# Four stacked attention layers with feed-forward blocks over batched token sequences

A Trainium2 kernel in Tile, and a series of changes to it. Each change is traced through the code, then its result is given.

The kernel carries a batch through four attention layers in groups of `G` = 4 elements, and the memory tokens for layer 3, one column per element, are computed once for four groups. TensorE computes projections, transposes, scores and weighted sums into PSUM tiles of the pools `ps_sc`, `ps_tr` and `ps_mm`. ScalarE evacuates PSUM and applies the activations, VectorE takes the reductions and most elementwise steps, and GpSimd forms masks, reciprocal roots and parts of the rotary embedding. The layers are Python generators, and the main loop alternates the trace of `layer3` for one group with that of `up_to_layer2` for the next. The dependencies recorded on each tile, and the slots that the tiles of one tag share, order the engines and the DMAs.

## The inputs

The reference program's inputs, by name, type and shape:

~~~text
x: float32 [64, 128, 128]
ctx_1024: float32 [64, 77, 128]
fside_Bx16xSxS2_0: float32 [64, 16, 128, 77]
mask_Bx16xSxS2_bk0: bool [64, 16, 128, 77]
mask_Bx1x1xS2_if1: int32 [64, 1, 1, 77]
L0_xattn_Wq: float32 [128, 128]
L0_xattn_bq: float32 [128]
L0_xattn_Wk: float32 [128, 128]
L0_xattn_bk: float32 [128]
L0_xattn_Wv: float32 [128, 128]
L0_xattn_bv: float32 [128]
L0_xattn_W1: float32 [512, 128]
L0_xattn_b1: float32 [512]
L0_xattn_W2: float32 [128, 512]
L0_xattn_b2: float32 [128]
L0_xattn_ln_g: float32 [128]
L0_xattn_ln_b: float32 [128]
L1_xattn_Wq: float32 [128, 128]
L1_xattn_bq: float32 [128]
L1_xattn_Wk: float32 [128, 128]
L1_xattn_bk: float32 [128]
L1_xattn_Wv: float32 [128, 128]
L1_xattn_bv: float32 [128]
L1_xattn_Wo: float32 [128, 128]
L1_xattn_bo: float32 [128]
L1_xattn_gamma: float32 [128]
L1_xattn_beta: float32 [128]
L2_xattn_wv: float32 [8, 8]
L2_xattn_wk: float32 [8, 8]
L2_xattn_wq: float32 [8, 8]
L2_xattn_w_out: float32 [128, 128]
L2_xattn_b_out: float32 [128]
L2_xattn_g1: float32 [128]
L2_xattn_beta1: float32 [128]
L2_xattn_w_ff1: float32 [128, 512]
L2_xattn_b_ff1: float32 [512]
L2_xattn_w_ff2: float32 [512, 128]
L2_xattn_b_ff2: float32 [128]
L2_xattn_g2: float32 [128]
L2_xattn_beta2: float32 [128]
L3_xattn_attn_norm_w: float32 [128]
L3_xattn_to_qkv_w: float32 [128, 3072]
L3_xattn_to_out_w: float32 [1024, 128]
L3_xattn_persist_mem: float32 [16, 16, 64]
L3_xattn_mem_pool_norm_w: float32 [128]
L3_xattn_to_mem_tokens_w: float32 [128, 128]
L3_xattn_ff_norm_w: float32 [128]
L3_xattn_ff_w1: float32 [128, 682]
L3_xattn_ff_b1: float32 [682]
L3_xattn_ff_w2: float32 [341, 128]
L3_xattn_ff_b2: float32 [128]
~~~

## The kernel

This version passes the check below.

~~~python
from contextlib import ExitStack
import numpy as np
import concourse.bass as bass
import concourse.tile as tile
from concourse import mybir
from concourse._compat import with_exitstack
F32 = mybir.dt.float32
I32 = mybir.dt.int32
U8 = mybir.dt.uint8
BF16 = mybir.dt.bfloat16
AF = mybir.ActivationFunctionType
ALU = mybir.AluOpType
AX = mybir.AxisListType
P = 128
S2 = 77
H = 16
DH = 8
G = 4
BLOCK = 4
FF = 4
QD = 4
QR = 32
VW = 24 + H * QR
DH3 = 64
SEG = 64
NPM = 16
NM = 16
KE = SEG + 1 + NPM
FF3 = ((0, 128), (128, 128), (256, 85))
DFF3 = 341
@with_exitstack
def four_layers(ctx: ExitStack, tc: tile.TileContext, a: dict, out: bass.AP):
    nc = tc.nc
    B = out.shape[0]
    SB = BLOCK * G
    CT = G * S2
    PSUM = bass.MemoryType.PSUM
    const = ctx.enter_context(tc.tile_pool(name="const", bufs=1))
    store = ctx.enter_context(tc.tile_pool(name="store", bufs=2))
    ps_sc = ctx.enter_context(tc.tile_pool(name="ps_sc", bufs=2, space=PSUM))
    ps_tr = ctx.enter_context(tc.tile_pool(name="ps_tr", bufs=2, space=PSUM))
    ps_mm = ctx.enter_context(tc.tile_pool(name="ps_mm", bufs=2, space=PSUM))
    proj = ctx.enter_context(tc.tile_pool(name="proj", bufs=2))
    att = ctx.enter_context(tc.tile_pool(name="att", bufs=2))
    act = ctx.enter_context(tc.tile_pool(name="act", bufs=1))
    small = ctx.enter_context(tc.tile_pool(name="small", bufs=4))
    def load(name, shape, src=None):
        t = const.tile(shape, F32, tag=f"w_{name}", name=f"w_{name}")
        queue = nc.scalar if name.startswith(("L1", "L2", "L3")) else nc.sync
        queue.dma_start(t, a[name] if src is None else src)
        return t
    def column(name):
        return load(name, [P, 1], a[name].unsqueeze(1))
    def row(name):
        return load(name, [1, P], a[name].unsqueeze(0))
    def spread(name, parts=P):
        return load(name, [parts, P], a[name].unsqueeze(0).to_broadcast([parts, P]))
    ident = load("c_ident", [P, P])
    hmask = load("c_hmask", [P, H])
    qmask = const.tile([P, QD], F32, tag="qmask", name="qmask")
    nc.vector.tensor_reduce(qmask, hmask.rearrange("p (j i) -> p i j", i=QD), AX.X, ALU.add)
    ident16 = const.tile([P, P], BF16, tag="ident16", name="ident16")
    nc.vector.tensor_copy(ident16, ident)
    first16 = const.tile([P, P], BF16, tag="first16", name="first16")
    nc.vector.memset(first16, 0.0)
    for j in range(4):
        nc.vector.memset(first16[QR * j : QR * j + 1, :], 1.0)
    ones = const.tile([1, P], F32, tag="ones", name="ones")
    nc.vector.memset(ones, 1.0)
    mhalf = const.tile([P, G], F32, tag="mhalf", name="mhalf")
    nc.vector.memset(mhalf, -0.5)
    xs = {}
    def bank(pool, shape, name):
        tag = {id(ps_tr): "tr", id(ps_mm): "mm"}[id(pool)]
        t = pool.tile([P, 512], F32, tag=tag, name=name)
        n = 1
        for d in shape[1:]:
            n *= d
        v = t[: shape[0], :n]
        if len(shape) == 3:
            v = v.rearrange("p (i j) -> p i j", j=shape[2])
        return v
    def two_banks(name):
        return ps_sc.tile([P, 2, 512], F32, tag="sc", name=name)
    def load_ctx(g):
        cT = proj.tile([P, CT], F32, tag="cT", name=f"cT{g}")
        nc.sync.dma_start(cT, a["ctxT"][:, g * CT : (g + 1) * CT])
        return cT
    def transposed(x, name, scale=None, tag="xT"):
        pt = bank(ps_tr, [P, G, P], f"{name}_p")
        for b in range(G):
            nc.tensor.transpose(pt[:, b, :], x[:, b, :], ident)
        xT = act.tile([P, G, P], F32, tag=tag, name=name, bufs=2 if tag == "xT" else 1)
        if scale is None:
            nc.scalar.copy(xT, pt)
        else:
            nc.scalar.activation(xT, pt, AF.Copy, scale=scale)
        return xT
    def rstd_of(var, eps, name):
        r = small.tile([P, G], F32, tag="rstd", name=name)
        nc.gpsimd.tensor_scalar(r, var, eps, None, ALU.add)
        nc.gpsimd.tensor_tensor(r, r, mhalf, ALU.pow)
        return r
    def moments(x, name):
        st = small.tile([P, G, 6], F32, tag="st", name=f"{name}_st")
        mv = small.tile([P, G, 2], F32, tag="mv", name=f"{name}_mv")
        for b in range(G):
            nc.vector.bn_stats(st[:, b, :], x[:, b, :])
        for b in range(G):
            nc.vector.bn_aggr(mv[:, b, :], st[:, b, :])
        return mv
    def layer_norm(x, gain, shift, dst, name):
        mv = moments(x, name)
        r = rstd_of(mv[:, :, 1], 1e-5, f"{name}_r")
        for b in range(G):
            nc.vector.tensor_scalar(
                dst[:, b, :], x[:, b, :], mv[:, b, 0:1], r[:, b : b + 1], ALU.subtract, ALU.mult
            )
        shape = [P, G, P]
        nc.gpsimd.tensor_tensor(dst, dst, gain.unsqueeze(1).to_broadcast(shape), ALU.mult)
        nc.gpsimd.tensor_tensor(dst, dst, shift.unsqueeze(1).to_broadcast(shape), ALU.add)
    def rms_scaled(x, name):
        mv = moments(x, name)
        ms = small.tile([P, G], F32, tag="ms", name=f"{name}_ms")
        nc.gpsimd.tensor_tensor(ms, mv[:, :, 0], mv[:, :, 0], ALU.mult)
        nc.gpsimd.tensor_tensor(ms, ms, mv[:, :, 1], ALU.add)
        r = rstd_of(ms, 1.1920929e-07, f"{name}_r")
        y = act.tile([P, G, P], F32, tag="y3", name=f"{name}_y")
        for b in range(G):
            nc.vector.tensor_scalar(y[:, b, :], x[:, b, :], r[:, b : b + 1], None, ALU.mult)
        return y
    def dense(xT, w, bias, name, chunks=1):
        po = bank(ps_mm, [P, G, P], name)
        if bias is not None:
            nc.tensor.matmul(
                po, ones, bias.unsqueeze(1).to_broadcast([1, G, P]), start=True, stop=False
            )
        for b in range(G):
            for c in range(chunks):
                x = xT[:, c, b * P : (b + 1) * P]
                nc.tensor.matmul(
                    po[:, b, :], x, w[:, c, :], start=False, stop=(b == G - 1 and c == chunks - 1)
                )
        return po
    vwide = [const.tile([S2, 2, VW], F32, tag=f"vwide{i}", name=f"vwide{i}") for i in range(3)]
    for t in vwide:
        nc.gpsimd.memset(t, 0.0)
    turn = [0]
    def keys_values(cT, wk, bk, wv, bv, name):
        pk = bank(ps_mm, [P, CT], f"{name}_pk")
        nc.tensor.matmul(pk, wk, cT, start=True, stop=True)
        kT = proj.tile([P, G, S2], F32, tag="kT", name=f"{name}_k")
        if bk is None:
            nc.scalar.copy(kT.rearrange("p b k -> p (b k)"), pk)
        else:
            nc.scalar.activation(kT.rearrange("p b k -> p (b k)"), pk, AF.Identity, bias=bk)
        pv = bank(ps_mm, [S2, G, P], f"{name}_pv")
        for b in range(G):
            nc.tensor.matmul(pv[:, b, :], cT[:, b * S2 : (b + 1) * S2], wv, start=True, stop=True)
        va = []
        pv4 = pv.rearrange("p b (h d) -> p b h d", d=DH)
        for b in range(0, G, 2):
            t = vwide[turn[0] % 3]
            turn[0] += 1
            dst = t[:, :, 24:].rearrange("p b (h w) -> p b h w", w=QR)[:, :, :, 0:DH]
            if bv is None:
                nc.scalar.copy(dst, pv4[:, b : b + 2])
            else:
                nc.vector.tensor_tensor(
                    dst,
                    pv4[:, b : b + 2],
                    bv.rearrange("p (h d) -> p h d", d=DH).unsqueeze(1).to_broadcast([S2, 2, H, DH]),
                    ALU.add,
                )
            va += [t[:, 0, :], t[:, 1, :]]
        return kT, va
    def queries(xT, wq, bq, name):
        pq = bank(ps_mm, [P, G * P], f"{name}_pq")
        nc.tensor.matmul(pq, wq, xT, start=True, stop=True)
        qT = proj.tile([P, G * P], F32, tag="qT", name=f"{name}_q")
        if bq is None:
            nc.scalar.copy(qT, pq)
        else:
            nc.scalar.activation(qT, pq, AF.Identity, bias=bq)
        return qT
    def keys_first(s, heads, keys, name):
        pt = bank(ps_tr, [keys, 4, P], f"{name}_pt{heads[0]}")
        for j, h in enumerate(heads):
            nc.tensor.transpose(pt[:, j, :], s[:, h, :], ident)
        sT = att.tile([KE, 4, P], F32, tag="sT", name=f"{name}_sT{heads[0]}", bufs=4)
        nc.scalar.copy(sT[:keys], pt)
        return sT[:keys]
    def attend(qT, kT, va, pen, first, after, scale, name):
        o = act.tile([P, G * P], F32, tag="o", name=f"{name}_o")
        def probabilities(b):
            n = f"{name}_{b}"
            kb = att.tile([P, QD, S2], F32, tag="kb", name=f"{n}_kb")
            nc.gpsimd.tensor_tensor(
                kb,
                kT[:, b, :].unsqueeze(1).to_broadcast([P, QD, S2]),
                qmask.unsqueeze(2).to_broadcast([P, QD, S2]),
                ALU.mult,
            )
            s = att.tile([P, H, S2], F32, tag="s", name=f"{n}_s")
            mx = small.tile([P, H], F32, tag="mx", name=f"{n}_mx")
            for half in range(2):
                h0 = 8 * half
                pb = two_banks(f"{n}_ps{half}")
                ps = pb[:, :, : QD * S2].rearrange("p c (i k) -> p c i k", k=S2)
                if pen is not None:
                    for c in range(2):
                        r = slice(QR * (2 * half + c), QR * (2 * half + c) + pen(b)[2])
                        if pen(b)[2] == P:
                            r = slice(0, P)
                        nc.tensor.matmul(
                            ps[:, c],
                            pen(b)[0][r],
                            pen(b)[1][r].unsqueeze(1).to_broadcast([r.stop - r.start, QD, S2]),
                            start=True,
                            stop=False,
                        )
                for c in range(2):
                    r = slice(QR * (2 * half + c), QR * (2 * half + c) + QR)
                    nc.tensor.matmul(
                        ps[:, c],
                        qT[r, b * P : (b + 1) * P],
                        kb[r],
                        start=pen is None,
                        stop=True,
                    )
                d = s[:, h0 : h0 + 8, :].rearrange("p (c i) k -> p c i k", c=2)
                m = mx[:, h0 : h0 + 8].rearrange("p (c i) -> p c i", c=2)
                if first is not None:
                    first(b, h0, d, ps)
                    continue
                nc.vector.tensor_reduce(m, ps, AX.X, ALU.max)
                nc.vector.tensor_tensor(
                    d, ps, m.unsqueeze(3).to_broadcast([P, 2, QD, S2]), ALU.subtract
                )
            if first is not None:
                after(b, s)
                nc.vector.tensor_reduce(mx, s, AX.X, ALU.max)
                nc.vector.tensor_tensor(
                    s, s, mx.unsqueeze(2).to_broadcast([P, H, S2]), ALU.subtract
                )
            nc.scalar.activation(s, s, AF.Exp, scale=scale)
            rs = small.tile([P, H], F32, tag="rs", name=f"{n}_rs")
            nc.vector.tensor_reduce(rs, s, AX.X, ALU.add)
            nc.vector.reciprocal(rs, rs)
            ri = att.tile([P, H, DH], F32, tag="ri", name=f"{n}_ri")
            nc.gpsimd.tensor_copy(ri, rs.unsqueeze(2).to_broadcast([P, H, DH]))
            return s, ri
        def weighted(b, s, ri):
            n = f"{name}_{b}"
            pa = bank(ps_mm, [P, 2, P], f"{n}_pa")
            rT = att.tile([P, P], F32, tag="rT", name=f"{n}_rT")
            nc.tensor.transpose(pa[:, 1, :], ri.rearrange("p h d -> p (h d)"), ident)
            heads = [[QD * j + c for j in range(4)] for c in range(QD)]
            ahead = keys_first(s, heads[0], S2, n)
            for c in range(QD):
                sT = ahead
                if c < 3:
                    ahead = keys_first(s, heads[c + 1], S2, n)
                for j, h in enumerate(heads[c]):
                    w0 = 24 + QR * h - DH * c
                    nc.tensor.matmul(
                        pa[QR * j : QR * j + QR, 0, :],
                        va[b][:, w0 : w0 + QR],
                        sT[:, j, :],
                        start=c == 0,
                        stop=c == QD - 1,
                    )
            nc.scalar.copy(rT, pa[:, 1, :])
            nc.vector.tensor_tensor(o[:, b * P : (b + 1) * P], pa[:, 0, :], rT, ALU.mult)
        s = [probabilities(0)]
        yield
        for b in range(G):
            if b + 1 < G:
                s.append(probabilities(b + 1))
                yield
            weighted(b, *s[b])
            yield
        return o
    inv8 = 1.0 / float(np.sqrt(np.float32(DH)))
    wq0, wk0, wv0 = load("L0_WqT", [P, P]), load("L0_WkT", [P, P]), load("L0_WvT", [P, P])
    bq0, bk0 = column("L0_bq"), column("L0_bk")
    bv0 = spread("L0_bv", S2)
    gain0, shift0 = spread("L0_ln_g"), spread("L0_ln_b")
    pen0 = load("c_causal0", [P, S2])
    w01 = load("L0_W1T", [P, FF * P])
    b01 = load("L0_b1", [P, FF], a["L0_b1"].rearrange("(c p) -> p c", p=P))
    w02 = load("L0_W2T", [P, FF, P], a["L0_W2T"].rearrange("(c p) m -> p c m", p=P))
    b02 = row("L0_b2")
    pen016 = const.tile([P, S2], BF16, tag="pen016", name="pen016")
    nc.vector.tensor_copy(pen016, pen0)
    def pen_causal(b):
        return ident16, pen016, P
    def layer0_attention(g, mT):
        cT = load_ctx(g)
        xT = act.tile([P, G * P], F32, tag="xT", name=f"x0T{g}", bufs=2)
        nc.sync.dma_start(xT, a["xT"][:, g * G * P : (g + 1) * G * P])
        x = act.tile([P, G, P], F32, tag="y", name=f"x0_{g}")
        nc.sync.dma_start(x, a["x"][g * G : (g + 1) * G].rearrange("b p d -> p b d"))
        nc.vector.tensor_reduce(mT, cT.rearrange("p (b k) -> p b k", k=S2), AX.X, ALU.add)
        kT, va = keys_values(cT, wk0, bk0, wv0, bv0, f"a0_{g}")
        qT = queries(xT, wq0, bq0, f"a0_{g}")
        oT = yield from attend(qT, kT, va, pen_causal, None, None, inv8, f"a0_{g}")
        po = bank(ps_tr, [P, G, P], f"a0_{g}_po")
        for b in range(G):
            nc.tensor.transpose(po[:, b, :], oT[:, b * P : (b + 1) * P], ident)
        nc.vector.tensor_tensor(x, x, po, ALU.add)
        xs[g] = store.tile([P, G, P], F32, tag=f"xs{g % BLOCK}", name=f"xs{g}")
        layer_norm(x, gain0, shift0, xs[g], f"n0_{g}")
    def layer0_feed_forward(g):
        xT = transposed(xs[g], f"f0_{g}_xT").rearrange("p b t -> p (b t)")
        hT = p3.tile([P, FF, G * P], F32, tag="h", name=f"f0_{g}_h")
        for c in range(FF):
            ph = bank(ps_mm, [P, G * P], f"f0_{g}_ph{c}")
            nc.tensor.matmul(ph, w01[:, c * P : (c + 1) * P], xT, start=True, stop=True)
            nc.scalar.activation(hT[:, c, :], ph, AF.Gelu, bias=b01[:, c : c + 1])
        po = dense(hT, w02, b02, f"f0_{g}_po", FF)
        nc.vector.tensor_tensor(xs[g], xs[g], po, ALU.add)
    bq1, bk1 = column("L1_bq"), column("L1_bk")
    wq1, wk1, wv1 = load("L1_WqT", [P, P]), load("L1_WkT", [P, P]), load("L1_WvT", [P, P])
    bv1 = spread("L1_bv", S2)
    wo1 = load("L1_WoT", [P, 1, P], a["L1_WoT"].unsqueeze(1))
    bo1 = row("L1_bo")
    gain1, shift1 = spread("L1_gamma"), spread("L1_beta")
    far = const.tile([P, 1], F32, tag="far", name="far")
    nc.vector.memset(far, -3.0e38)
    def block_diagonal(name):
        rep = load(name, [P, DH])
        t = const.tile([P, H, DH], F32, tag=f"d_{name}", name=f"d_{name}")
        nc.gpsimd.tensor_tensor(
            t,
            rep.unsqueeze(1).to_broadcast([P, H, DH]),
            hmask.unsqueeze(2).to_broadcast([P, H, DH]),
            ALU.mult,
        )
        return t.rearrange("p h d -> p (h d)")
    wq2, wk2, wv2 = (block_diagonal(f"L2_{x}") for x in ("wq", "wk", "wv"))
    wo2 = load("L2_w_out", [P, 1, P], a["L2_w_out"].unsqueeze(1))
    bo2 = row("L2_b_out")
    gain21, shift21 = spread("L2_g1"), spread("L2_beta1")
    gain22, shift22 = spread("L2_g2"), spread("L2_beta2")
    w21 = load("L2_w_ff1", [P, FF * P])
    b21 = load("L2_b_ff1", [P, FF], a["L2_b_ff1"].rearrange("(c p) -> p c", p=P))
    w22 = load("L2_w_ff2", [P, FF, P], a["L2_w_ff2"].rearrange("(c p) m -> p c m", p=P))
    b22 = row("L2_b_ff2")
    wqkv = load("L3_to_qkv_w", [P, 3 * H * DH3])
    wo3 = load("L3_to_out_w", [P, 8, P], a["L3_to_out_w"].rearrange("(c p) m -> p c m", p=P))
    anorm, fnorm, mnorm = column("L3_attn_norm_w"), column("L3_ff_norm_w"), column("L3_mem_pool_norm_w")
    cosT, sinT = load("c_cos", [P, P]), load("c_sin", [P, P])
    pen3 = load("c_causal3", [P, KE])
    wmem = load("L3_to_mem_tokens_w", [P, P])
    w31 = load("L3_ff_w1", [P, 2 * DFF3])
    w32 = const.tile([P, 3, P], F32, tag="w32", name="w32")
    b31 = const.tile([P, 2, 3], F32, tag="b31", name="b31")
    for c, (o0, n) in enumerate(FF3):
        nc.scalar.dma_start(w32[:n, c, :], a["L3_ff_w2"][o0 : o0 + n, :])
        for i in range(2):
            src = a["L3_ff_b1"][i * DFF3 + o0 : i * DFF3 + o0 + n].unsqueeze(1)
            nc.scalar.dma_start(b31[:n, i, c : c + 1], src)
    hb31 = const.tile([P, 3], F32, tag="hb31", name="hb31")
    for c, (o0, n) in enumerate(FF3):
        nc.vector.tensor_scalar(hb31[:n, c : c + 1], b31[:n, 1, c : c + 1], 0.5, None, ALU.mult)
    b32 = row("L3_ff_b2")
    def memory_tokens(mT, k):
        nb = mT.shape[1]
        kmem = store.tile([P, 8, nb], F32, tag="kmem", name=f"kmem{k}")
        vmem = store.tile([nb, H, DH3 + 1], F32, tag="vmem", name=f"vmem{k}", bufs=1)
        pm = bank(ps_tr, [nb, P], f"mem{k}_p0")
        nc.tensor.transpose(pm, mT, ident)
        mn = small.tile([nb, P], F32, tag="mn", name=f"mem{k}_n", bufs=1)
        nc.scalar.activation(mn, pm, AF.Copy, scale=1.0 / S2)
        sq = small.tile([nb, P], F32, tag="sq", name=f"mem{k}_sq", bufs=1)
        ss = small.tile([nb, 1], F32, tag="ss", name=f"mem{k}_ss", bufs=1)
        nc.scalar.activation(sq, mn, AF.Square, accum_out=ss)
        nc.gpsimd.tensor_scalar(ss, ss, 1.0 / P, 1.1920929e-07, ALU.mult, ALU.add)
        nc.gpsimd.tensor_tensor(ss, ss, mhalf[:nb, 0:1], ALU.pow)
        nc.vector.tensor_scalar(mn, mn, ss, None, ALU.mult)
        pm = bank(ps_tr, [P, nb], f"mem{k}_p1")
        nc.tensor.transpose(pm, mn, ident[:nb, :nb])
        pooled = small.tile([P, nb], F32, tag="pooled", name=f"mem{k}_pooled", bufs=1)
        nc.scalar.activation(pooled, pm, AF.Copy, scale=mnorm)
        pm = bank(ps_mm, [P, nb], f"mem{k}_p2")
        nc.tensor.matmul(pm, wmem, pooled, start=True, stop=True)
        tokT = small.tile([P, nb], F32, tag="tokT", name=f"mem{k}_tokT", bufs=1)
        nc.scalar.copy(tokT, pm)
        pm = bank(ps_mm, [P, 8, nb], f"mem{k}_p3")
        for c in range(8):
            w = wqkv[:, (8 + c) * P : (9 + c) * P]
            nc.tensor.matmul(pm[:, c, :], w, tokT, start=True, stop=True)
        nc.scalar.copy(kmem, pm)
        nc.vector.memset(vmem[:, :, DH3], float(NM))
        for c in range(2):
            pm = bank(ps_mm, [nb, 512], f"mem{k}_p4{c}")
            w = wqkv[:, (16 + 4 * c) * P : (20 + 4 * c) * P]
            nc.tensor.matmul(pm, tokT, w, start=True, stop=True)
            nc.scalar.activation(
                vmem[:, 8 * c : 8 * c + 8, 0:DH3],
                pm.rearrange("p (h d) -> p h d", d=DH3),
                AF.Copy,
                scale=float(NM),
            )
        return kmem, vmem
    p3 = ctx.enter_context(tc.tile_pool(name="p3", bufs=1))
    kext = [p3.tile([P, 8, 2, KE], F32, tag=f"kext{i}", name=f"kext{i}") for i in range(2)]
    vext = [p3.tile([KE, 2, H, DH3 + 1], F32, tag=f"vext{i}", name=f"vext{i}") for i in range(2)]
    for i in range(2):
        nc.vector.memset(vext[i][:, :, :, DH3], 1.0)
        for s in range(2):
            nc.scalar.dma_start(kext[i][:, :, s, SEG + 1 : KE], a["L3_pmK"])
            nc.scalar.dma_start(vext[i][SEG + 1 : KE, s, :, 0:DH3], a["L3_pmV"])
    swap = [i ^ 1 for i in range(32)]
    def layer1(g, cT):
        def first(b, h0, dst, ps):
            i = g * G + b
            if h0 == 0:
                w = att.tile([P, H, S2], F32, tag="fs", name=f"fs{i}")
                nc.sync.dma_start(w, a["fside"][i])
                m = att.tile([P, H, S2], U8, tag="fm", name=f"fm{i}")
                nc.sync.dma_start(m, a["fmask"][i])
                first.now = w, m
            w, _ = first.now
            nc.vector.tensor_tensor(
                dst, ps, w[:, h0 : h0 + 8, :].rearrange("p (c i) k -> p c i k", c=2), ALU.mult
            )
        def after(b, s):
            _, m = first.now
            nc.vector.copy_predicated(s, m, far.unsqueeze(2).to_broadcast([P, H, S2]))
        kT, va = keys_values(cT, wk1, bk1, wv1, bv1, f"a1_{g}")
        xT = transposed(xs[g], f"a1_{g}_xT").rearrange("p b t -> p (b t)")
        qT = queries(xT, wq1, bq1, f"a1_{g}")
        oT = yield from attend(qT, kT, va, None, first, after, inv8, f"a1_{g}")
        yield
        po = dense(oT.unsqueeze(1), wo1, bo1, f"a1_{g}_po")
        y = act.tile([P, G, P], F32, tag="y", name=f"a1_{g}_y")
        nc.vector.tensor_tensor(y, xs[g], po, ALU.add)
        layer_norm(y, gain1, shift1, xs[g], f"n1_{g}")
    def layer2(g, cT):
        mi = proj.tile([P, CT], I32, tag="mi", name=f"mi{g}", bufs=1)
        nc.sync.dma_start(
            mi, a["cmask"][g * CT : (g + 1) * CT].unsqueeze(0).to_broadcast([P, CT])
        )
        pen = proj.tile([P, G, S2], BF16, tag="pen2", name=f"pen2_{g}")
        nc.gpsimd.tensor_scalar(
            pen.rearrange("p b k -> p (b k)"), mi, 0.0, -1e20, ALU.is_equal, ALU.mult
        )
        def pen_keys(b):
            return first16, pen[:, b, :], QR
        kT, va = keys_values(cT, wk2, None, wv2, None, f"a2_{g}")
        xT = transposed(xs[g], f"a2_{g}_xT").rearrange("p b t -> p (b t)")
        qT = queries(xT, wq2, None, f"a2_{g}")
        scale = 1.0 / float(np.sqrt(np.float32(P)))
        oT = yield from attend(qT, kT, va, pen_keys, None, None, scale, f"a2_{g}")
        po = dense(oT.unsqueeze(1), wo2, bo2, f"a2_{g}_po")
        y = act.tile([P, G, P], F32, tag="y", name=f"a2_{g}_y")
        nc.vector.tensor_tensor(y, xs[g], po, ALU.add)
        x = act.tile([P, G, P], F32, tag="o", name=f"a2_{g}_x")
        layer_norm(y, gain21, shift21, x, f"n2_{g}")
        yield
        xT = transposed(x, f"f2_{g}_xT").rearrange("p b t -> p (b t)")
        hT = p3.tile([P, FF, G * P], F32, tag="h", name=f"f2_{g}_h")
        for c in range(FF):
            ph = bank(ps_mm, [P, G * P], f"f2_{g}_ph{c}")
            nc.tensor.matmul(ph, w21[:, c * P : (c + 1) * P], xT, start=True, stop=True)
            nc.scalar.activation(hT[:, c, :], ph, AF.Relu, bias=b21[:, c : c + 1])
        po = dense(hT, w22, b22, f"f2_{g}_po", FF)
        nc.vector.tensor_tensor(x, x, po, ALU.add)
        layer_norm(x, gain22, shift22, xs[g], f"m2_{g}")
    def rope(n, xT, first, dst):
        for half in range(2):
            pq = bank(ps_mm, [P, 4, P], f"{n}_p{half}")
            for j in range(4):
                w = wqkv[:, (first + 4 * half + j) * P : (first + 4 * half + j + 1) * P]
                nc.tensor.matmul(pq[:, j, :], w, xT, start=True, stop=True)
            ro = p3.tile([P, 4, P], F32, tag="ro", name=f"{n}_ro{half}", bufs=2)
            nc.vector.stream_shuffle(ro, pq, swap)
            co = p3.tile([P, 4, P], F32, tag="co", name=f"{n}_co{half}", bufs=2)
            nc.vector.tensor_tensor(co, pq, cosT.unsqueeze(1).to_broadcast([P, 4, P]), ALU.mult)
            nc.gpsimd.tensor_tensor(ro, ro, sinT.unsqueeze(1).to_broadcast([P, 4, P]), ALU.mult)
            d = dst(half)
            if len(d.shape) == 4:
                ro, co = (t.rearrange("p c (s t) -> p c s t", t=SEG) for t in (ro, co))
            nc.gpsimd.tensor_tensor(d, co, ro, ALU.add)
    def head(slot):
        c, j = divmod(slot, 4)
        return 8 * (c // 2) + 2 * j + c % 2
    def layer3_probabilities(i, xT, kmem, vmem):
        n = f"a3_{i}"
        kx, vx = kext[i % 2], vext[i % 2]
        qT = p3.tile([P, 8, P], F32, tag="q3", name=f"{n}_q")
        rope(f"{n}_q", xT, 0, lambda half: qT[:, 4 * half : 4 * half + 4, :])
        yield
        rope(f"{n}_k", xT, 8, lambda half: kx[:, 4 * half : 4 * half + 4, :, 0:SEG])
        nc.gpsimd.tensor_copy(kx[:, :, :, SEG], kmem[:, :, i % SB : i % SB + 1].to_broadcast([P, 8, 2]))
        yield
        vs = p3.tile([P, H, DH3], F32, tag="vs", name=f"{n}_vs")
        for half in range(2):
            pv = bank(ps_mm, [P, 512], f"{n}_pv{half}")
            w = wqkv[:, (16 + 4 * half) * P : (20 + 4 * half) * P]
            nc.tensor.matmul(pv, xT, w, start=True, stop=True)
            pv3 = pv.rearrange("p (h d) -> p h d", d=DH3)
            nc.scalar.copy(vx[0:SEG, 0, 8 * half : 8 * half + 8, 0:DH3], pv3[0:SEG])
            nc.scalar.copy(vs[SEG:P, 8 * half : 8 * half + 8, :], pv3[SEG:P])
        nc.sync.dma_start(vx[0:SEG, 1, :, 0:DH3], vs[SEG:P])
        for s in range(2):
            nc.sync.dma_start(vx[SEG : SEG + 1, s], vmem[i % SB : i % SB + 1])
        yield
        sc = att.tile([P, H, KE], F32, tag="s3", name=f"{n}_s")
        for half in range(2):
            pb = two_banks(f"{n}_ps{half}")
            ps = pb[:, :, : 4 * KE].rearrange("p c (j k) -> p c j k", k=KE)
            for j in range(4):
                for c in range(2):
                    h = head(4 * (2 * half + c) + j)
                    r = slice(DH3 * (h % 2), DH3 * (h % 2) + DH3)
                    for s in range(2):
                        nc.tensor.matmul(
                            ps[SEG * s : SEG * s + SEG, c, j, :],
                            qT[r, h // 2, SEG * s : SEG * s + SEG],
                            kx[r, h // 2, s, :],
                            start=True,
                            stop=True,
                        )
            nc.vector.tensor_tensor(
                sc[:, 8 * half : 8 * half + 8, :].rearrange("p (c j) k -> p c j k", c=2),
                ps,
                pen3.unsqueeze(1).unsqueeze(1).to_broadcast([P, 2, 4, KE]),
                ALU.add,
            )
        mx = small.tile([P, H], F32, tag="mx", name=f"{n}_mx")
        nc.vector.tensor_reduce(mx, sc, AX.X, ALU.max)
        nc.vector.tensor_tensor(sc, sc, mx.unsqueeze(2).to_broadcast([P, H, KE]), ALU.subtract)
        nc.scalar.activation(sc, sc, AF.Exp, scale=DH3**-0.5)
        return sc
    def layer3_weighted(i, sc, x):
        n = f"a3_{i}"
        vx = vext[i % 2]
        o = p3.tile([P, 2, 4, 2, DH3], F32, tag="o3", name=f"{n}_o")
        ahead = keys_first(sc, range(4), KE, n)
        for c in range(4):
            sT = ahead
            if c < 3:
                ahead = keys_first(sc, range(4 * c + 4, 4 * c + 8), KE, n)
            pa = bank(ps_mm, [P, 4, DH3 + 1], f"{n}_pa{c}")
            for j in range(4):
                h = head(4 * c + j)
                for s in range(2):
                    nc.tensor.matmul(
                        pa[SEG * s : SEG * s + SEG, j, :],
                        sT[:, j, SEG * s : SEG * s + SEG],
                        vx[:, s, h, :],
                        start=True,
                        stop=True,
                    )
            rs = small.tile([P, 4], F32, tag="rs3", name=f"{n}_rs{c}")
            nc.vector.reciprocal(rs, pa[:, :, DH3])
            nc.vector.tensor_tensor(
                o[:, c // 2, :, c % 2, :],
                pa[:, :, 0:DH3],
                rs.unsqueeze(2).to_broadcast([P, 4, DH3]),
                ALU.mult,
            )
            yield
        of = o.rearrange("p a j e d -> p (a j e d)")
        oT = p3.tile([P, 8, P], F32, tag="oT3", name=f"{n}_oT")
        for half in range(2):
            pt = bank(ps_tr, [P, 4, P], f"{n}_po{half}")
            for j in range(4):
                c = 4 * half + j
                nc.tensor.transpose(pt[:, j, :], of[:, c * P : (c + 1) * P], ident)
            nc.scalar.copy(oT[:, 4 * half : 4 * half + 4, :], pt)
        po = bank(ps_mm, [P, P], f"{n}_out")
        for c in range(8):
            nc.tensor.matmul(po, oT[:, c, :], wo3[:, c, :], start=(c == 0), stop=(c == 7))
        nc.vector.tensor_tensor(x, x, po, ALU.add)
    def layer3(g, kmem, vmem):
        x = xs[g]
        y = rms_scaled(x, f"n3_{g}")
        xT = transposed(y, f"a3_{g}_xT", anorm, "x3")
        yield
        sc = [(yield from layer3_probabilities(g * G, xT[:, 0, :], kmem, vmem))]
        yield
        for b in range(G):
            if b + 1 < G:
                i = g * G + b + 1
                sc.append((yield from layer3_probabilities(i, xT[:, b + 1, :], kmem, vmem)))
                yield
            yield from layer3_weighted(g * G + b, sc[b], x[:, b, :])
            yield
        y = rms_scaled(x, f"m3_{g}")
        xT = transposed(y, f"f3_{g}_xT", fnorm, "x3").rearrange("p b t -> p (b t)")
        uT = p3.tile([P, FF, G * P], F32, tag="h", name=f"f3_{g}_u")
        for c, (o0, n) in enumerate(FF3):
            pa = bank(ps_mm, [n, G * P], f"f3_{g}_pa{c}")
            nc.tensor.matmul(pa, w31[:, o0 : o0 + n], xT, start=True, stop=True)
            pg = bank(ps_mm, [n, G * P], f"f3_{g}_pg{c}")
            nc.tensor.matmul(pg, w31[:, DFF3 + o0 : DFF3 + o0 + n], xT, start=True, stop=True)
            th = p3.tile([P, G * P], F32, tag="ro", name=f"f3_{g}_th{c}", bufs=2)
            nc.scalar.activation(th[:n], pg, AF.Tanh, scale=0.5, bias=hb31[:n, c : c + 1])
            nc.gpsimd.tensor_scalar(th[:n], th[:n], 0.5, 0.5, ALU.mult, ALU.add)
            nc.vector.scalar_tensor_tensor(
                th[:n], pg, b31[:n, 1, c : c + 1], th[:n], ALU.add, ALU.mult
            )
            nc.vector.scalar_tensor_tensor(
                uT[:n, c, :], pa, b31[:n, 0, c : c + 1], th[:n], ALU.add, ALU.mult
            )
        po = bank(ps_mm, [P, G, P], f"f3_{g}_po")
        nc.tensor.matmul(po, ones, b32.unsqueeze(1).to_broadcast([1, G, P]), start=True, stop=False)
        for b in range(G):
            for c, (_, n) in enumerate(FF3):
                nc.tensor.matmul(
                    po[:, b, :],
                    uT[:n, c, b * P : (b + 1) * P],
                    w32[:n, c, :],
                    start=False,
                    stop=(b == G - 1 and c == 2),
                )
        res = act.tile([P, G, P], F32, tag="y3", name=f"f3_{g}_res")
        nc.vector.tensor_tensor(res, x, po, ALU.add)
        nc.sync.dma_start(out[g * G : (g + 1) * G].rearrange("b p d -> p b d"), res)
    NG = B // G
    mT = {}
    def layer0(g):
        if g % BLOCK == 0:
            mT[g // BLOCK] = store.tile([P, min(SB, B - g * G)], F32, tag="mT", name=f"mT{g}")
        j = g % BLOCK * G
        yield from layer0_attention(g, mT[g // BLOCK][:, j : j + G])
    def up_to_layer2(g):
        if g + BLOCK - 1 < NG:
            yield from layer0(g + BLOCK - 1)
        if g % BLOCK == 0:
            for i in range(g, min(g + BLOCK, NG)):
                layer0_feed_forward(i)
        cT = load_ctx(g)
        yield from layer1(g, cT)
        yield
        yield from layer2(g, cT)
    for g in range(min(BLOCK - 1, NG)):
        for _ in layer0(g):
            pass
    for _ in up_to_layer2(0):
        pass
    mem = None
    for g in range(NG):
        if g % BLOCK == 0:
            mem = memory_tokens(mT[g // BLOCK], g // BLOCK)
        chains = [layer3(g, *mem)]
        if g + 1 < NG:
            chains.append(up_to_layer2(g + 1))
        while chains:
            chains = [c for c in chains if next(c, chains) is not chains]
def _laid_out(i):
    c = np.ascontiguousarray
    def weight(name):
        return np.asarray(i[name])
    x, ctx = np.asarray(i["x"]), np.asarray(i["ctx_1024"])
    d = {
        "x": c(x),
        "xT": c(x.reshape(-1, P).T),
        "ctxT": c(ctx.reshape(-1, P).T),
        "fside": c(np.asarray(i["fside_Bx16xSxS2_0"]).transpose(0, 2, 1, 3)),
        "fmask": c(np.asarray(i["mask_Bx16xSxS2_bk0"]).transpose(0, 2, 1, 3)),
        "cmask": c(np.asarray(i["mask_Bx1x1xS2_if1"]).reshape(-1)),
    }
    for layer, names in (("L0", ("Wq", "Wk", "Wv", "W1", "W2")), ("L1", ("Wq", "Wk", "Wv", "Wo"))):
        for n in names:
            d[f"{layer}_{n}T"] = c(weight(f"{layer}_xattn_{n}").T)
    same = {
        "L0": ("bq", "bk", "bv", "b1", "b2", "ln_g", "ln_b"),
        "L1": ("bq", "bk", "bv", "bo", "gamma", "beta"),
        "L2": ("w_out", "b_out", "g1", "beta1", "w_ff1", "b_ff1", "w_ff2", "b_ff2", "g2", "beta2"),
        "L3": (
            "attn_norm_w", "to_qkv_w", "to_out_w", "mem_pool_norm_w", "to_mem_tokens_w",
            "ff_norm_w", "ff_w1", "ff_b1", "ff_w2", "ff_b2",
        ),
    }
    for layer, names in same.items():
        for n in names:
            d[f"{layer}_{n}"] = c(weight(f"{layer}_xattn_{n}"))
    for n in ("wq", "wk", "wv"):
        d[f"L2_{n}"] = c(np.tile(weight(f"L2_xattn_{n}"), (H, 1)))
    pm = weight("L3_xattn_persist_mem")
    d["L3_pmK"] = c(pm.reshape(8, 2, NPM, DH3).transpose(1, 3, 0, 2).reshape(P, 8, NPM))
    d["L3_pmV"] = c(pm.transpose(1, 0, 2))
    f32 = np.float32
    tok, part = np.arange(P)[:, None], np.arange(P)
    d["c_ident"] = np.eye(P, dtype=f32)
    d["c_hmask"] = (part[:, None] // DH == np.arange(H)[None]).astype(f32)
    d["c_causal0"] = np.where(np.arange(S2)[None] <= tok, f32(0), f32(-1e9)).astype(f32)
    key = np.arange(KE)[None]
    d["c_causal3"] = np.where((key <= tok % SEG) | (key >= SEG), f32(0), f32(-1e30)).astype(f32)
    inv = f32(1.0) / f32(10000.0) ** (np.arange(0, DH3, 2, dtype=f32) / f32(DH3))
    ang = np.repeat(part.astype(f32)[:, None] * inv[None], 2, axis=-1)
    sign = np.where(np.arange(DH3) % 2 == 0, f32(-1), f32(1))
    d["c_cos"] = c(np.tile(np.cos(ang).T, (2, 1)).astype(f32))
    d["c_sin"] = c(np.tile((np.sin(ang) * sign[None]).T, (2, 1)).astype(f32))
    return d
def build(arrays, n_batch):
    import concourse.bacc as bacc
    nc = bacc.Bacc("TRN2", target_bir_lowering=False, num_devices=1)
    aps = {
        k: nc.dram_tensor(f"in_{k}", v.shape, mybir.dt.from_np(v.dtype), kind="ExternalInput").ap()
        for k, v in arrays.items()
    }
    out = nc.dram_tensor("out_0", (n_batch, P, P), F32, kind="ExternalOutput").ap()
    with tile.TileContext(nc) as tc:
        four_layers(tc, aps, out)
    return nc
def kernel(**inputs):
    from concourse.bass_utils import run_bass_kernel_spmd
    arrays = _laid_out(inputs)
    nc = build(arrays, inputs["x"].shape[0])
    r = run_bass_kernel_spmd(nc, [{f"in_{k}": v for k, v in arrays.items()}], core_ids=[0])
    return r.results[0]["out_0"]
~~~

## The check

Each version is built for the chip and then run in the instruction-level simulator with its race detector on. The run must end, and the outputs must be finite and agree with the reference within bounds. A version can fail by a data race (a PSUM bank conflict among them), a semaphore race, a deadlock, NaN or inf, wrong values, a read of memory that it has not written, or a refusal by the build. The simulator fills memory that was never written with NaN and refuses most reads of bytes that still belong to an earlier tile. Tile gives a tile its slot at its first write; tiles of one tag take their slots in the order in which the code first writes them, while other ready work may be reordered; a deadlock over slots is found when the kernel is built.

## Change 1, to the kernel above

~~~diff
--- before.py
+++ after.py
@@ -57,8 +57,7 @@
         return load(name, [parts, P], a[name].unsqueeze(0).to_broadcast([parts, P]))
     ident = load("c_ident", [P, P])
     hmask = load("c_hmask", [P, H])
-    qmask = const.tile([P, QD], F32, tag="qmask", name="qmask")
-    nc.vector.tensor_reduce(qmask, hmask.rearrange("p (j i) -> p i j", i=QD), AX.X, ALU.add)
+    qmask = load("c_qmask", [P, QD])
     ident16 = const.tile([P, P], BF16, tag="ident16", name="ident16")
     nc.vector.tensor_copy(ident16, ident)
     first16 = const.tile([P, P], BF16, tag="first16", name="first16")
@@ -533,7 +532,7 @@
         mx = small.tile([P, H], F32, tag="mx", name=f"{n}_mx")
         nc.vector.tensor_reduce(mx, sc, AX.X, ALU.max)
         nc.vector.tensor_tensor(sc, sc, mx.unsqueeze(2).to_broadcast([P, H, KE]), ALU.subtract)
-        nc.scalar.activation(sc, sc, AF.Exp, scale=DH3**-0.5)
+        nc.scalar.activation(sc, sc, AF.Exp)
         return sc
     def layer3_weighted(i, sc, x):
         n = f"a3_{i}"
@@ -688,6 +687,7 @@
     f32 = np.float32
     tok, part = np.arange(P)[:, None], np.arange(P)
     d["c_ident"] = np.eye(P, dtype=f32)
+    d["c_qmask"] = (part[:, None] % QR // DH == np.arange(QD)[None]).astype(f32)
     d["c_hmask"] = (part[:, None] // DH == np.arange(H)[None]).astype(f32)
     d["c_causal0"] = np.where(np.arange(S2)[None] <= tok, f32(0), f32(-1e9)).astype(f32)
     key = np.arange(KE)[None]
~~~

`qmask` is now loaded from a host array `c_qmask` instead of being reduced from `hmask`, and the `AF.Exp` activation in `layer3_probabilities` is called without its `scale` argument. Two things are to be checked: whether the logits that `AF.Exp` reads from `sc` carry the factor `DH3**-0.5` that the reference applies, and whether `c_qmask` holds the values that the reduction of `hmask` gave.

`_laid_out` copies `L3_to_qkv_w`, `L3_to_mem_tokens_w` and the norm weights unchanged, and only reorders the axes of the persistent keys. `rope` multiplies by cosines and signed sines and adds. The matmuls contract `qT` with `kx`, `pen3` adds 0 or -1e30, and the row maximum is subtracted. No step up to there holds `DH3**-0.5`, and `inv8` goes only to the `attend` calls of layers 0 and 1.

The Trainium skill's page "ScalarE: Activation LUTs" gives an activation as `func(scale * in + bias)`, so `scale` was the only entry for the factor 0.125. Without it each exponent is 8 times too large: a raw gap of 8 between two keys gives a weight ratio of about 2981 in place of 2.72. The values stay finite, since the maximum is subtracted, but the wrong averages enter `x` and then `out`.

For `c_qmask`, the reduction gives 1 where `p // 8 % 4` equals the column, and `p % 32 // 8` is the same number. That place holds.

Verdict: it gives wrong values.

Result: the version gave wrong values.

~~~text
output 0 (64, 128, 128): relative error 4.069e-01 (under 2e-2 is asked for); farthest at (2, 18, 23): -2.720463275909424 for 9.323600769042969
~~~

## Change 2, to the kernel above

~~~diff
--- before.py
+++ after.py
@@ -57,8 +57,7 @@
         return load(name, [parts, P], a[name].unsqueeze(0).to_broadcast([parts, P]))
     ident = load("c_ident", [P, P])
     hmask = load("c_hmask", [P, H])
-    qmask = const.tile([P, QD], F32, tag="qmask", name="qmask")
-    nc.vector.tensor_reduce(qmask, hmask.rearrange("p (j i) -> p i j", i=QD), AX.X, ALU.add)
+    qmask = load("c_qmask", [P, QD])
     ident16 = const.tile([P, P], BF16, tag="ident16", name="ident16")
     nc.vector.tensor_copy(ident16, ident)
     first16 = const.tile([P, P], BF16, tag="first16", name="first16")
@@ -688,6 +687,7 @@
     f32 = np.float32
     tok, part = np.arange(P)[:, None], np.arange(P)
     d["c_ident"] = np.eye(P, dtype=f32)
+    d["c_qmask"] = (part[:, None] % QR // DH == np.arange(QD)[None]).astype(f32)
     d["c_hmask"] = (part[:, None] // DH == np.arange(H)[None]).astype(f32)
     d["c_causal0"] = np.where(np.arange(S2)[None] <= tok, f32(0), f32(-1e9)).astype(f32)
     key = np.arange(KE)[None]
~~~

`qmask` is now loaded by DMA from a host array `c_qmask` built in `_laid_out`, where it was reduced on the chip from `hmask`. Two things are to be checked: whether `c_qmask` equals, for every partition and column, the sum over `j` that `tensor_reduce` took of `hmask`, and whether the load of `qmask` is complete before the `kb` multiply in `probabilities` reads it.

`c_hmask` is 1 where `p // 8` equals the head `h`. The pattern `"p (j i) -> p i j"` with `i=QD` splits `h` into 4j + i, so the reduction summed the four heads with the same i. At most one of them matches a partition, and the sum is 1 exactly where `p // 8 % 4` equals i. The new array compares `p % 32 // 8` with i. For partition 45 both give 1, and in general the remainder by 32 followed by the division by 8 is the quotient by 8 taken modulo 4. The arrays agree in all 128 by 4 entries, and both are float32.

`load` writes the tile `w_c_qmask` by one DMA from `nc.sync`, and the `kb` multiply reads it on GpSimd. The read after write is recorded on the tile, so the multiply waits for the DMA's semaphore. The Trainium skill's page "DMA: Bandwidth & Descriptors" says that the full count of 16 means that all data has landed. The tag is unique in `const`, and no later line writes the tile.

Verdict: it passes the check.

Result: the version passed the check.

## Change 3, to the kernel above

~~~diff
--- before.py
+++ after.py
@@ -533,7 +533,7 @@
         mx = small.tile([P, H], F32, tag="mx", name=f"{n}_mx")
         nc.vector.tensor_reduce(mx, sc, AX.X, ALU.max)
         nc.vector.tensor_tensor(sc, sc, mx.unsqueeze(2).to_broadcast([P, H, KE]), ALU.subtract)
-        nc.scalar.activation(sc, sc, AF.Exp, scale=DH3**-0.5)
+        nc.scalar.activation(sc, sc, AF.Exp)
         return sc
     def layer3_weighted(i, sc, x):
         n = f"a3_{i}"
~~~

The `AF.Exp` activation on `sc` in `layer3_probabilities` is called without the argument `scale=DH3**-0.5`. Two things are to be checked: whether the row sums that `layer3_weighted` takes from column `DH3` of `pa` use the same exponentials as the weighted values, and whether the factor `DH3**-0.5` enters the layer 3 scores somewhere between `rope` and `AF.Exp`.

`keys_first` transposes slices of `sc` into `sT`, and one matmul per head and segment multiplies `sT` by `vx[:, s, h, :]`, which has 65 columns. Columns 0 to 63 hold values. Column 64 holds 1.0 from the memset of `vext`, except in the memory row, where `vmem` brings 16.0 beside values scaled by 16. Sum and weighted values thus come from the same exponentials, and the quotient is a proper average. This place holds, but the division removes only a common multiplier, not a factor inside the exponent.

`rope` projects with `wqkv` as loaded, multiplies by `cosT` and `sinT` and adds. `kmem` and `L3_pmK` enter `kx` unscaled. After the score matmuls come only the addition of `pen3` and the subtraction of `mx`. None of these carries 64**-0.5 = 0.125, and `AF.Exp` now has no `scale`.

Every exponent is therefore 8 times that of the version it starts from, and each ratio of two exponentials becomes its eighth power. The averages stay finite but are wrong, and they pass through `x` and `res` to `out`.

Verdict: it gives wrong values.

Result: the version gave wrong values.

~~~text
output 0 (64, 128, 128): relative error 4.069e-01 (under 2e-2 is asked for); farthest at (2, 18, 23): -2.720463514328003 for 9.323604583740234
~~~
